# A change to a kernel

A Trainium2 kernel in raw Bass. Each change is traced through the code before it is run; then its result is given, and at the end why.

## The inputs

From the reference program:

~~~python
kernel_name = 'mk_gnn_preln_d1_gnn_r64_1d95f7'
_drawn_inputs = setup_inputs
def setup_inputs(seed: int=0):
    np.random.seed(seed)
    _w = jnp.asarray
    def _rec_inputs():
        import jax
        import jax.numpy as jnp
        _gk = jax.random.key(seed)
        x = -0.0009044 + 1 * jax.random.normal(jax.random.fold_in(_gk, 1), (100000, 32), jnp.float32)
        src = jax.random.randint(jax.random.fold_in(_gk, 2), (25000,), 0, 100000, jnp.int32)
        dst = jnp.minimum((100000 * jax.random.uniform(jax.random.fold_in(_gk, 3), (25000,)) ** 2.0).astype(jnp.int32), 99999)
        _o = jnp.argsort(dst, stable=True)
        src = src[_o]
        dst = dst[_o]
        edge_attr3_2x32 = -8.16379e-05 + 0.999858 * jax.random.normal(jax.random.fold_in(_gk, 12), (25000, 2, 32), jnp.float32)
        return (x, src, dst, edge_attr3_2x32)
    x, src, dst, edge_attr3_2x32 = _rec_inputs()
    def _L0_gnn_setup():
        import jax, jax.numpy as jnp
        import numpy as np
        N = 50000
        E = 25000
        H = 2
        F = 32
        IN = 32
        OUT = 32
        NEG_SLOPE = 0.2
        key = jax.random.key(seed)
        ks = jax.random.split(key, 11)
        s = 0.1
        return {'feat': jax.random.normal(ks[0], (N, IN), jnp.float32), 'r_feat': jax.random.normal(ks[1], (E, H, F), jnp.float32), 'src': jax.random.randint(ks[2], (E,), 0, N), 'dst': jax.random.randint(ks[3], (E,), 0, N), 'W1': jax.random.normal(ks[4], (IN, OUT), jnp.float32) * s, 'b1': jnp.zeros((OUT,), jnp.float32), 'W2s': jax.random.normal(ks[5], (IN, H * F), jnp.float32) * s, 'b2s': jnp.zeros((H * F,), jnp.float32), 'W2d': jax.random.normal(ks[6], (IN, H * F), jnp.float32) * s, 'b2d': jnp.zeros((H * F,), jnp.float32), 'attn': jax.random.normal(ks[7], (1, H, F), jnp.float32) * s}
    _L0_gnn_all = _L0_gnn_setup()
    _L0_gnn_in = {k: v for k, v in _L0_gnn_all.items() if k in ('W1', 'b1', 'W2s', 'b2s', 'W2d', 'b2d', 'attn')}
    del _L0_gnn_all
    return {'x': x, 'src': src, 'dst': dst, 'edge_attr3_2x32': edge_attr3_2x32, 'L0_gnn_W1': _L0_gnn_in['W1'], 'L0_gnn_b1': _L0_gnn_in['b1'], 'L0_gnn_W2s': _L0_gnn_in['W2s'], 'L0_gnn_b2s': _L0_gnn_in['b2s'], 'L0_gnn_W2d': _L0_gnn_in['W2d'], 'L0_gnn_b2d': _L0_gnn_in['b2d'], 'L0_gnn_attn': _L0_gnn_in['attn']}
def setup_inputs(seed=0):
    import zlib
    import numpy as np
    out = dict(_drawn_inputs(seed))
    spreads = {'L0_gnn_b1': (0.0, 0.1), 'L0_gnn_b2s': (0.0, 0.8), 'L0_gnn_b2d': (0.0, 0.8)}
    factors = {'edge_attr3_2x32': 8.0, 'L0_gnn_W2s': 8.0, 'L0_gnn_W2d': 8.0, 'L0_gnn_attn': 8.0}
    for name, (base, spread) in spreads.items():
        noise = np.random.default_rng([zlib.crc32(name.encode()), seed]).standard_normal(out[name].shape)
        drawn = base * np.exp(spread * noise) if base else spread * noise
        out[name] = jnp.asarray(drawn.astype(out[name].dtype))
    for name, factor in factors.items():
        out[name] = (out[name] * factor).astype(out[name].dtype)
    return out
~~~

## The kernel

This version passes the check below. Parts that the changes do not touch are left out, as marked.

~~~python
import concourse.bass as bass
from concourse import mybir
from contextlib import ExitStack
def gnn_kernel(nc, x, src, dst, edge_attr, W1, b1, W2s, b2s, W2d, b2d, attn, out):
    fp32, bf16, i32 = mybir.dt.float32, mybir.dt.bfloat16, mybir.dt.int32
    ALU, ACT, AX = mybir.AluOpType, mybir.ActivationFunctionType, mybir.AxisListType
    ds = bass.ds
    N, F = x.shape
    E, H, _ = edge_attr.shape
    HF = H * F
    P = 128
    G = P // F
    EPS, SLOPE = 1e-5, 0.2
    BIG = 1.5e38
    NOWHERE = 2 * N
    EP = 128
    C = -(-E // EP)
    CA = 64
    COLS = (CA, C - CA)
    COL0 = (0, CA)
    EDGE0 = (0, EP * CA)
    EXT0 = (0, CA + 2)
    CB = COLS[1]
    LASTROW = E - EDGE0[1] - (EP - 1) * CB
    PADS = CB - LASTROW
    EA = 112
    EARLY = 4
    SINGLE = 7
    SINGLE0 = C - SINGLE
    AT_ONCE = 4
    STORED = 4
    STORED_AT_ONCE = 6
    assert C % G == 0 and CA % G == 0 and 0 < LASTROW <= CB and EARLY <= G
    def block_cols(k):
        return slice(COL0[k], COL0[k] + COLS[k])
    def groups_of(c, sizes, total):
        out_ = []
        for n in sizes:
            out_.append((c, n))
            c += n
        assert sum(sizes) == total and all(n % G == 0 for n in sizes)
        return tuple(out_)
    def units_of(n):
        return tuple((c, min(2 * G, n - c)) for c in range(0, n, 2 * G))
    NC = 16
    GA = CA // NC
    GROUPS = groups_of(0, [NC] * GA, CA) + groups_of(CA, [NC] * (CB // NC - 1) + [12, CB % NC + 4], CB)
    NG = len(GROUPS)
    UNITS = [units_of(n) for _, n in GROUPS]
    FIRST = [sum(len(u) for u in UNITS[:g]) for g in range(NG + 1)]
# ... lines 51 to 58 left out
    def third_with(g):
        t = g - GA
        return t if 0 <= t < T3[0] else None
    def rows_before(g):
        return FIRST3[min(max(g - GA, 0), T3[0])]
    PIECE = 2500
    PIECES = E // PIECE
    KEY = 1 << 15
    assert PIECES * PIECE == E and EP * C < KEY
    PN = 125
    PA = 112
    NN = N // PN
    U = 4 * G
    MU = 4
    MN = MU * U
    NU = NN // U
    CHUNKS = tuple((u, min(MU, NU - u)) for u in range(0, NU, MU))
    M = len(CHUNKS)
    XB = 3
    assert N == PN * NN and NN == NU * U
    MBEFORE = 2
    assert M - MBEFORE <= NG - 2
    x_n = x.rearrange("(p n) f -> p n f", p=PN)
    out_n = out.rearrange("(p n) f -> p n f", p=PN)
    BIAS_STEPS = 9
    WEIGHT_DMAS = 16 * 7
    r_e = edge_attr.rearrange("e h f -> e (h f)")
    ctx = ExitStack()
    with ctx:
        def sb(name, shape, dt=fp32):
            return ctx.enter_context(nc.sbuf_tensor(name, shape, dt))
        def pb(name):
            return ctx.enter_context(nc.psum_tensor(name, [P, 512], fp32))
        def sem(name):
            return ctx.enter_context(nc.semaphore(name))
        def flat(v):
            return v.rearrange("p a b -> p (a b)")
        def over(v, w=F):
            return v.rearrange("p (a b) -> p a b", b=1).to_broadcast([*v.shape, w])
        ident = sb("ident", [P, P])
        w2s_blocks = sb("w2s_blocks", [P, G * HF])
        w2d_blocks = sb("w2d_blocks", [P, G * HF])
        w1_blocks = sb("w1_blocks", [P, G * F])
        w_all = [sb(f"w_all{i}", [P, w.shape[1]]) for i, w in enumerate((W2s, W2d, W1))]
        ones = sb("ones", [P, P], bf16)
        BIAS = {"b2s": (0, G * HF), "b2sd": (G * HF, 2 * G * HF), "b1": (2 * G * HF, 2 * G * HF + G * F)}
        NB = 2 * G * HF + G * F
        PARTS = (0, 32, 64)
        bias_parts = sb("bias_parts", [P, NB], bf16)
        attn_all = sb("attn_all", [P, HF])
        eps = sb("eps", [P, 1])
        ones_col = sb("ones_col", [P, 1])
        src_idx = sb("src_idx", [EP, C], i32)
        dst_idx = sb("dst_idx", [EP, C], i32)
        dst_ext = sb("dst_ext", [EP, C + 4], i32)
        dst_f = sb("dst_f", [EP, C + 4])
        cont = sb("cont", [EP, C])
        cnext = sb("cnext", [EP, C])
        last = sb("last", [EP, C])
        head = sb("head", [EP, C])
        tail_f = sb("tail_f", [EP, C])
        reset = sb("reset", [EP, C])
        reset_next = sb("reset_next", [EP, C])
        reset_head = sb("reset_head", [EP, C])
        reset_tail = sb("reset_tail", [EP, C])
        close = sb("close", [EP, C])
        cont_in = sb("cont_in", [EP, C])
        scat_idx = sb("scat_idx", [EP, C], i32)
        single_idx = sb("single_idx", [1, EP * SINGLE], i32)
        fix_f = sb("fix_f", [EP, 2])
        fix_idx = sb("fix_idx", [EP, 2], i32)
        whole = sb("whole", [EP, 4, F])
        whole_row = sb("whole_row", [F, 4, EP])
        reset_row = sb("reset_row", [F, 4, EP])
        border = sb("border", [EP, 1], i32)
        border_f = sb("border_f", [EP, 1])
        mask = sb("mask", [EP, CA])
        state = sb("state", [H, 6])
        downs = sb("downs", [EP, 1])
        unsorted = sb("unsorted", [1, 1], i32)
        er = sb("er", [EP, C, HF])
        ends = sb("ends", [EP, 2, C, F])
        base = ends[:, 1, :, :]
# ... lines 142 to 147 left out
        hte = [sb(f"hte{i}", [P, 4 * EP]) for i in (0, 1)]
# ... lines 149 to 170 left out
        fix_in = sb("fix_in", [EP, F])
        fix_t = sb("fix_t", [F, EP])
        fix_rows = [sb(f"fix_rows{k}", [EP, F]) for k in (0, 1)]
        col_place = sb("col_place", [EP, 1], i32)
        col_src = sb("col_src", [EP, 1], i32)
        col_dst = sb("col_dst", [EP, 1], i32)
        col_attr = sb("col_attr", [EP, HF])
        cont_f = [sb(f"cont_f{b}", [EP, F, max(N3)]) for b in (0, 1)]
        ut = sb("ut", [P, 2 * EP])
        xce_flat = xce[:].rearrange("p s c f -> p (s c f)")
        sqe_flat = sqe[:].rearrange("p s c f -> p (s c f)")
        bias = xce_flat[:, 0:NB]
        b2d_row = xce_flat[:, NB:NB + G * HF]
        bias_rest = sqe_flat[:, 0:NB]
        bias_part = flat(leak[:])[:, 0:3 * NB // 2].bitcast(bf16).rearrange("p (a b) -> p a b", a=3)
        ends_flat = ends[:].rearrange("p s c f -> p (s c f)")
        others = ends_flat[:, 0:PIECE].bitcast(i32)
        others_key = ends_flat[:, PIECE:2 * PIECE]
        others_no = ends_flat[:, 2 * PIECE:3 * PIECE]
# ... lines 190 to 195 left out
        def last_part(k):
            at, n = [COL0[k] * F], N3[k]
            def reuse(a, b):
                v = ends_flat[:, at[0]:at[0] + a * b].rearrange("p (a b) -> p a b", b=b)
                at[0] += a * b
                assert at[0] <= (COL0[k] + COLS[k]) * F
                return v
            return reuse(n * H, F), [reuse(F, n), reuse(F, n)], reuse(F, n), [reuse(n, F), reuse(n, F)]
        z, run_of, closed_of, run_t = zip(*(last_part(k) for k in (0, 1)))
        def f_by_c(v, n):
            return flat(v)[:, 0:F * n].rearrange("p (f c) -> p f c", c=n)
        def block_of(t):
            return (0, t) if t < T3[0] else (1, t - T3[0])
# ... lines 209 to 217 left out
        def in_psum(n, parts=EP):
            at = few[0]
            few[0] += n
            assert few[0] <= 512
            return ps_few[0:parts, at:at + n]
# ... lines 223 to 232 left out
        src_sorted = nc.dram_tensor("src_sorted", [EP * C, 1], i32, kind="Internal").ap()
        dst_sorted = nc.dram_tensor("dst_sorted", [EP * C, 1], i32, kind="Internal").ap()
        src_single = nc.dram_tensor("src_single", [EP * SINGLE, 1], i32, kind="Internal").ap()
        scat_single = nc.dram_tensor("scat_single", [EP * STORED, 1], i32, kind="Internal").ap()
        attr_sorted = nc.dram_tensor("attr_sorted", [EP * C, HF], fp32, kind="Internal").ap()
        s_src = [sem(f"s_src{k}") for k in (0, 1)]
# ... lines 239 to 242 left out
        s_w = sem("s_w")
        s_attr = [sem(f"s_attr{k}") for k in (0, 1)]
        s_ident = sem("s_ident")
        s_const = sem("s_const")
        s_blocks = sem("s_blocks")
        s_load = [sem(f"s_load{b}") for b in range(XB)]
        s_store = [sem(f"s_store{b}") for b in range(XB)]
        s_early = sem("s_early")
        s_sorted = sem("s_sorted")
        s_single = sem("s_single")
        s_single_idx = sem("s_single_idx")
        s_again = sem("s_again")
        s_flag0 = sem("s_flag0")
        s_downs = sem("s_downs")
        s_down = sem("s_down")
        s_flag = sem("s_flag")
        s_iota = sem("s_iota")
        s_others = sem("s_others")
        s_prep = sem("s_prep")
        s_differ = sem("s_differ")
        s_count = sem("s_count")
# ... lines 264 to 330 left out
        s_scat = sem("s_scat")
        s_single_scat = sem("s_single_scat")
# ... lines 333 to 348 left out
        def biased(which):
            c0, c1 = BIAS[which]
            return bias_parts[:, c0:c1]
        def rows_full(k):
            return ((0, EP, CA),) if k == 0 else ((0, EA, CB), (EA, EP - 1, CB), (EP - 1, EP, LASTROW))
        def gathered(g):
            c0, n = GROUPS[g]
            early = EARLY if g == 0 else 0
            single = SINGLE if g == NG - 1 else 0
            return 16 * (2 * (n - early) - single)
        IDX_DMAS = (1, 3 + (PADS > 0))
        def load_indices(engine, k, tile, of, done):
            c0 = COL0[k]
            for p0, p1, n in rows_full(k):
                e0 = EDGE0[k] + p0 * COLS[k]
                engine.dma_start(tile[p0:p1, c0:c0 + n],
                                 of[e0:e0 + (p1 - p0 - 1) * COLS[k] + n].rearrange("(p c) -> p c", c=n)).then_inc(done[k], 16)
            if k == 1 and PADS:
                engine.dma_start(tile[EP - 1:EP, C - PADS:C], of[0:PADS].rearrange("(p c) -> p c", p=1)).then_inc(done[k], 16)
        EXT_DMAS = 6
        def here_of(v, k):
            return v[:, EXT0[k] + 1:EXT0[k] + 1 + COLS[k]]
        def prev_of(v, k):
            return v[:, EXT0[k]:EXT0[k] + COLS[k]]
        def next_of(v, k):
            return v[:, EXT0[k] + 2:EXT0[k] + 2 + COLS[k]]
        def move(engine, m, out_of_x):
            u, n = CHUNKS[m]
            for p0, p1 in ((0, PA), (PA, PN)):
                here = xm[m % XB][p0:p1, 0:n * U, :]
                there = slice(u * U, (u + n) * U)
                if out_of_x:
                    engine.dma_start(here, x_n[p0:p1, there, :]).then_inc(s_load[m % XB], 16)
                else:
                    engine.dma_start(out_n[p0:p1, there, :], here).then_inc(s_store[m % XB], 16)
        block = ctx.enter_context(nc.Block(no_gpsimd_drain=True))
        @block.sync
        def _(sp):
            load_indices(sp, 0, dst_idx, dst, s_dst)
            sp.wait_ge(s_pads, 1)
            one_row = lambda a, b: dst[a:b].rearrange("(p c) -> p c", p=1)
            sp.dma_start(dst_ext[0:1, 1:CA + 2], one_row(0, CA + 1)).then_inc(s_ext, 16)
            for k, p0, p1 in ((0, 1, EA + 1), (0, EA + 1, EP), (1, 0, EA), (1, EA, EP - 1)):
                n = COLS[k]
                sp.dma_start(dst_ext[p0:p1, EXT0[k]:EXT0[k] + n + 2],
                             bass.AP(tensor=dst.tensor, offset=dst.offset + EDGE0[k] + p0 * n - 1, ap=[[n, p1 - p0], [1, n + 2]])
                             ).then_inc(s_ext, 16)
            sp.dma_start(dst_ext[EP - 1:EP, EXT0[1]:EXT0[1] + LASTROW + 1], one_row(E - LASTROW - 1, E)).then_inc(s_ext, 16)
            sp.dma_start(border[:], dst[EDGE0[1] - 1:EDGE0[1]].rearrange("(a c) -> a c", a=1).to_broadcast([EP, 1])
                         ).then_inc(s_border, 16)
            def load_attr(k):
                for p0, p1, n in rows_full(k):
                    e0 = EDGE0[k] + p0 * COLS[k]
                    sp.dma_start(er[p0:p1, COL0[k]:COL0[k] + n, :],
                                 r_e[e0:e0 + (p1 - p0 - 1) * COLS[k] + n, :].rearrange("(p c) j -> p c j", c=n)
                                 ).then_inc(s_attr[k], 16)
                if k == 1 and PADS:
                    sp.dma_start(er[EP - 1:EP, C - PADS:C, :], r_e[0:PADS, :].rearrange("(p c) j -> p c j", p=1)
                                 ).then_inc(s_attr[1], 16)
            sp.wait_ge(s_w, WEIGHT_DMAS)
            move(sp, 0, True)
            load_indices(sp, 1, dst_idx, dst, s_dst)
            load_attr(0)
            for m in range(1, XB):
                move(sp, m, True)
            load_attr(1)
            sp.wait_ge(s_single_idx, 32)
            for q in range(EP // AT_ONCE):
                n = AT_ONCE * SINGLE
                _, nodes = nc.values_load_multi_w_load_instructions(
                    single_idx[0:1, q * n:(q + 1) * n], engines=[mybir.EngineType.SP], min_val=0, max_val=N - 1,
                    skip_runtime_bounds_check_because="src has nodes of x")
                for i, v in enumerate(nodes):
                    p, j = q * AT_ONCE + i // SINGLE, SINGLE0 + i % SINGLE
                    sp.dma_start(ends[p:p + 1, 0, j, :], x[ds(v, 1), :]).then_inc(s_single, 16)
            sp.wait_ge(s_row, 1)
            sp.dma_start(scat_single.rearrange("(p c) w -> p (c w)", c=STORED), scat_idx[:, 0:STORED]).then_inc(s_single_idx, 16)
            sp.wait_ge(s_single_idx, 48)
            sp.dma_start(single_idx[0:1, 0:EP * STORED], scat_single.rearrange("(a p) w -> a (p w)", a=1)).then_inc(s_single_idx, 16)
            sp.wait_ge(s_single_idx, 64)
            for b in range(XB):
                sp.wait_ge(s_store[b], 32 * len(range(b, M, XB)))
            for p0 in range(0, EP, STORED_AT_ONCE):
                e0, e1 = p0 * STORED, min(p0 + STORED_AT_ONCE, EP) * STORED
                _, nodes = nc.values_load_multi_w_load_instructions(
                    single_idx[0:1, e0:e1], engines=[mybir.EngineType.SP], min_val=0, max_val=N - 1,
                    skip_runtime_bounds_check_because="a DMA to NOWHERE is skipped")
                for i, v in enumerate(nodes):
                    p, j = p0 + i // STORED, i % STORED
                    sp.dma_start(out[ds(v, 1), :], base[p:p + 1, j, :], bounds_check="skip_entire_dma").then_inc(s_single_scat, 16)
            sp.wait_ge(s_single_scat, 16 * EP * STORED)
        @block.gpsimd
        def _(pool):
            nc.gpsimd.memset(ident[:], 0.0).then_inc(s_ident, 1)
            pool.wait_ge(s_ident, 1)
            nc.gpsimd.affine_select(out=ident[:], in_=ident[:], compare_op=ALU.not_equal, fill=1.0, base=0,
                                    pattern=[[-1, P]], channel_multiplier=1).then_inc(s_ident, 1)
            def gather(j, done):
                for side, idx in ((0, src_idx), (1, dst_idx)):
                    if side == 0 and j >= SINGLE0:
                        continue
                    nc.gpsimd.indirect_dma_start(
                        ends[:, side, j, :], None, x,
                        bass.IndirectOffsetOnAxis(ap=idx[:, j:j + 1], axis=0)).then_inc(done, 16)
            pool.wait_ge(s_src[0], 16 * IDX_DMAS[0])
            pool.wait_ge(s_dst[0], 16 * IDX_DMAS[0])
            for j in range(EARLY):
                gather(j, s_early)
            pool.wait_ge(s_flag, 1)
            flag = pool.value_load(unsorted[0:1, 0:1], min_val=0, max_val=1)
            with pool.If(flag != 0):
                pool.wait_ge(s_early, 32 * EARLY)
                pool.wait_ge(s_src[1], 16 * IDX_DMAS[1])
                pool.wait_ge(s_dst[1], 16 * IDX_DMAS[1])
                for k in (0, 1):
                    nc.gpsimd.iota(iota_i[:, block_cols(k)], pattern=[[1, COLS[k]]], base=EDGE0[k], channel_multiplier=COLS[k]
                                   ).then_inc(s_iota, 1)
                nc.gpsimd.iota(iota_o, pattern=[[1, PIECE]], base=0, channel_multiplier=0).then_inc(s_iota, 1)
                with pool.Fori(0, PIECES) as j:
                    nc.gpsimd.dma_start(others, dst[ds(j * PIECE, PIECE)].rearrange("(a c) -> a c", a=1).to_broadcast([EP, PIECE])
                                        ).then_inc(s_others, 16)
                    pool.wait_ge(s_piece, j + 1)
                    pool.sem_inc(s_go, 1)
                with pool.Fori(0, C) as c:
                    pool.wait_ge(s_col, 4 * c + 4)
                    pool.sem_inc(s_go, 1)
                    for sorted_, col in ((src_sorted, col_src[:]), (dst_sorted, col_dst[:]), (attr_sorted, col_attr[:])):
                        nc.gpsimd.indirect_dma_start(sorted_, bass.IndirectOffsetOnAxis(ap=col_place[:], axis=0), col, None,
                                                     bounds_check=EP * C - 1, oob_is_err=False).then_inc(s_colscat, 16)
                pool.wait_ge(s_colscat, 3 * 16 * C)
                for k in (0, 1):
                    rows_of = lambda v: v[EDGE0[k]:EDGE0[k] + EP * COLS[k], :].rearrange("(p c) w -> p (c w)", p=EP)
                    nc.gpsimd.dma_start(src_idx[:, block_cols(k)], rows_of(src_sorted)).then_inc(s_reload, 16)
                    nc.gpsimd.dma_start(flat(er[:, block_cols(k), :]), rows_of(attr_sorted)).then_inc(s_reload, 16)
                one = lambda a, b: dst_sorted[a:b, :].rearrange("(p c) w -> p (c w)", p=1)
                nc.gpsimd.dma_start(dst_ext[0:1, 1:CA + 2], one(0, CA + 1)).then_inc(s_reload, 16)
                for k, p0 in ((0, 1), (1, 0)):
                    n = COLS[k]
                    nc.gpsimd.dma_start(dst_ext[p0:p0 + EP - 1, EXT0[k]:EXT0[k] + n + 2],
                                        bass.AP(tensor=dst_sorted.tensor, offset=dst_sorted.offset + EDGE0[k] + p0 * n - 1,
                                                ap=[[n, EP - 1], [1, n + 2]])).then_inc(s_reload, 16)
                nc.gpsimd.dma_start(dst_ext[EP - 1:EP, EXT0[1]:EXT0[1] + CB + 1], one(EP * C - CB - 1, EP * C)).then_inc(s_reload, 16)
                nc.gpsimd.dma_start(border[:], bass.AP(tensor=dst_sorted.tensor, offset=dst_sorted.offset + EDGE0[1] - 1,
                                                       ap=[[0, EP], [1, 1]])).then_inc(s_reload, 16)
                pool.wait_ge(s_resort, 2)
                for j in range(EARLY):
                    gather(j, s_again)
                pool.wait_ge(s_again, 32 * EARLY)
            for g, (c0, n) in enumerate(GROUPS):
                if g == GA:
                    pool.wait_ge(s_src[1], 16 * IDX_DMAS[1])
                    pool.wait_ge(s_dst[1], 16 * IDX_DMAS[1])
                for j in range(c0, c0 + n):
                    if j >= EARLY:
                        gather(j, s_gather[g])
            for b in range(XB):
                pool.wait_ge(s_store[b], 32 * len(range(b, M, XB)))
            def store_rows(idx, of):
                nc.gpsimd.indirect_dma_start(out, bass.IndirectOffsetOnAxis(ap=idx, axis=0), of, None,
                                             bounds_check=N - 1, oob_is_err=False).then_inc(s_scat, 16)
            for t, (c0, n) in enumerate(GROUPS3):
                k, _ = block_of(t)
                if t in (T0[1], NG3 - 1):
                    f = 0 if t == T0[1] else 1
                    pool.wait_ge(s_fixs, f + 1)
                    store_rows(fix_idx[:, f:f + 1], fix_rows[f][:])
                for i, (c, m) in enumerate(UNITS3[t]):
                    pool.wait_ge(s_row, FIRST3[t] + i + 1)
                    for j in range(max(c0 + c, STORED), c0 + c + m):
                        store_rows(scat_idx[:, j:j + 1], base[:, j, :])
            pool.wait_ge(s_scat, 16 * (C - STORED + 2))
        @block.scalar
        def _(act):
            load_indices(act, 0, src_idx, src, s_src)
            for dest, w in zip(w_all, (W2s, W2d, W1)):
                act.dma_start(dest[:], bass.AP(tensor=w.tensor, offset=w.offset, ap=[[0, G], [w.shape[1], F], [1, w.shape[1]]])
                              ).then_inc(s_w, 16)
            for dest, v in ((bias[:, 0:G * HF], b2s), (b2d_row, b2d), (bias[:, 2 * G * HF:NB], b1)):
                m = v.shape[0]
                act.dma_start(dest, bass.AP(tensor=v.tensor, offset=v.offset, ap=[[0, EP], [0, G], [1, m]])).then_inc(s_w, 16)
            act.dma_start(attn_all[:], attn.rearrange("a h f -> a (h f)").to_broadcast([P, HF])).then_inc(s_w, 16)
            load_indices(act, 1, src_idx, src, s_src)
            act.wait_ge(s_sorted, 1)
            act.wait_ge(s_src[1], 16 * IDX_DMAS[1])
            act.dma_start(src_single.rearrange("(p c) w -> p (c w)", c=SINGLE), src_idx[:, SINGLE0:C]).then_inc(s_single_idx, 16)
            act.wait_ge(s_single_idx, 16)
            act.dma_start(single_idx[0:1, 0:EP * SINGLE], src_single.rearrange("(a p) w -> a (p w)", a=1)).then_inc(s_single_idx, 16)
            act.wait_ge(s_const, 1)
            act.wait_ge(s_w, WEIGHT_DMAS)
            for dest, w in zip((w2s_blocks, w2d_blocks, w1_blocks), w_all):
                m = w.shape[1]
                for c in range(G):
                    nc.scalar.activation(dest[c * F:(c + 1) * F, c * m:(c + 1) * m], w[c * F:(c + 1) * F, :], ACT.Copy
                                         ).then_inc(s_blocks, 1)
            def node_square(m):
                n = CHUNKS[m][1] * U
                act.wait_ge(s_mcent, m + 1)
                nc.scalar.activation(sqm[:, 0:n, :], xcm[:, 0:n, :], ACT.Square).then_inc(s_msq, 1)
            def node_sqrt(m):
                n = CHUNKS[m][1] * U
                act.wait_ge(s_mvar, m + 1)
                nc.scalar.activation(stdm[:, 0:n], varm[:, 0:n], ACT.Sqrt, scale=1.0 / F, bias=eps[0:PN, :]).then_inc(s_mstd, 1)
            def node_relu(m):
                u0, n = CHUNKS[m]
                for u in range(u0, u0 + n):
                    act.wait_ge(s_tm, u + 1)
                    if u > 1:
                        act.wait_ge(s_om, u - 1)
                    nc.scalar.activation(htm[u % 2][:], ps_tm[:, 0:4 * PN], ACT.Relu).then_inc(s_htm, 1)
            def edge_relu(g, i):
                c, n = UNITS[g][i]
                q = FIRST[g] + i
                act.wait_ge(s_te, q + 1)
                if q > 1:
                    act.wait_ge(s_b, q - 1)
                nc.scalar.activation(hte[q % 2][:, 0:n // G * 2 * EP], ps_te[:, 0:n // G * 2 * EP], ACT.Relu).then_inc(s_hte, 1)
            def edge_small(g, i):
                c, n = UNITS[g][i]
                q = FIRST[g] + i
                act.wait_ge(s_s, q + 1)
                if q:
                    act.wait_ge(s_leak, q)
                nc.scalar.activation(small_s[:, 0:n * HF], ps_s[0:EP, 0:n * HF], ACT.Copy, scale=SLOPE).then_inc(s_small, 1)
            def node_store(m):
                act.wait_ge(s_done, CHUNKS[m][0] + CHUNKS[m][1])
                move(act, m, False)
            def node_load(m):
                act.wait_ge(s_store[m % XB], 32 * (m // XB))
                move(act, m, True)
# ... lines 578 to 585 left out
            def softmax_exp(k):
                for h in range(H):
                    act.wait_ge(s_less, H * k + h + 1)
                    p = prob[:, h, block_cols(k)]
                    nc.scalar.activation(p, p, ACT.Exp).then_inc(s_exp, 1)
            def third_exp(t):
                k, _ = block_of(t)
                c0, n = GROUPS3[t]
                if t > 1:
                    act.wait_ge(s_run, t - 1)
                nc.scalar.activation(
                    f_by_c(cont_f[t % 2][:], n),
                    cont_in[:, c0:c0 + n].rearrange("p (a c) -> p a c", a=1).to_broadcast([EP, F, n]),
                    ACT.Copy).then_inc(s_contf, 1)
                act.wait_ge(s_z, t + 1)
                nc.scalar.activation(z[k], z[k], ACT.Exp).then_inc(s_ez, 1)
            def third_rows(t):
                k, u = block_of(t)
                act.wait_ge(s_run, t + 1)
                if t > 1:
                    act.wait_ge(s_tu, FIRST3[t - 1])
                nc.scalar.activation(run_t[k][u % 2], run_of[k][u % 2].rearrange("p f c -> p c f"), ACT.Copy).then_inc(s_runt, 1)
                for i, (c, m) in enumerate(UNITS3[t]):
                    q = FIRST3[t] + i
                    act.wait_ge(s_tu, q + 1)
                    if q:
                        act.wait_ge(s_ou, q)
                    nc.scalar.activation(ut[:, 0:m // G * EP], ps_te[:, 0:m // G * EP], ACT.Copy).then_inc(s_ut, 1)
            for g, (c0, n) in enumerate(GROUPS):
                m = MBEFORE + g
                t = third_with(g)
                act.wait_ge(s_ecent, g + 1)
                nc.scalar.activation(sqe[:, :, 0:n, :], xce[:, :, 0:n, :], ACT.Square).then_inc(s_esq, 1)
                act.wait_ge(s_evar, g + 1)
                nc.scalar.activation(stde[:, 0:2 * n], vare[:, 0:2 * n], ACT.Sqrt, scale=1.0 / F, bias=eps[0:EP, :]).then_inc(s_estd, 1)
                if m - 1 < M:
                    node_store(m - 1)
                if m < M:
                    node_square(m)
                if t is not None:
                    third_exp(t)
                edge_relu(g, 0)
                if m < M:
                    node_sqrt(m)
                for i in range(1, len(UNITS[g])):
                    edge_relu(g, i)
                for i in range(len(UNITS[g])):
# ... lines 633 to 651 left out
        def _(pe):
            pe.wait_ge(s_downs, 1)
            nc.tensor.matmul(ps_te[0:1, 0:1], downs[:], ones_col[0:EP, :], start=True, stop=True).then_inc(s_down, 1)
            pe.wait_ge(s_ident, 2)
            def node_units(m):
                u0, n = CHUNKS[m]
                pe.wait_ge(s_mnorm, m + 1)
                def transposes(u):
                    if u > 0:
                        pe.wait_ge(s_htm, u)
                    for g in range(4):
                        a = (u - u0) * U + g * G
                        t = nc.tensor.transpose(ps_tm[:, g * PN:(g + 1) * PN], flat(xcm[:, a:a + G, :]), ident[0:PN, 0:PN])
                    t.then_inc(s_tm, 1)
# ... lines 666 to 686 left out
            def edge_transposes(g, i):
                c, n = UNITS[g][i]
                q = FIRST[g] + i
                if q:
                    pe.wait_ge(s_hte, q)
                for a in range(n // G):
                    for side in (0, 1):
                        o = 2 * a + side
                        t = nc.tensor.transpose(ps_te[:, o * EP:(o + 1) * EP],
                                                flat(xce[:, side, c + a * G:c + (a + 1) * G, :]), ident[0:EP, 0:EP])
                t.then_inc(s_te, 1)
            def softmax_rows(k):
                c0, c1 = COL0[k], COL0[k] + COLS[k] - 1
                for r, (left, right) in enumerate(((left_max, right_max), (left_sum, right_sum))):
                    e, w = 12 * k + 6 * r, 6 * k + 3 * r + 1
                    pe.wait_ge(s_ends, e + 2)
                    nc.tensor.transpose(ps_tm[0:H, 0:EP], fwd[:, :, c1], ident[0:EP, 0:EP]).then_inc(s_rowt, 1)
                    pe.wait_ge(s_ends, e + 4)
                    nc.tensor.transpose(ps_en[0:H, 0:EP], bwd[:, :, c0], ident[0:EP, 0:EP]).then_inc(s_rowt, 1)
                    pe.wait_ge(s_ends, e + 5)
                    nc.tensor.transpose(ps_s[0:EP, 0:H], left[0:H, 0:EP], ident[0:H, 0:H])
                    pe.wait_ge(s_ends, e + 6)
                    nc.tensor.transpose(ps_s[0:EP, H:2 * H], right[0:H, 1:EP + 1], ident[0:H, 0:H]).then_inc(s_rowt, 1)
            def third(t):
                k, u = block_of(t)
# ... lines 712 to 727 left out
            def fix(k):
                last_run = run_of[k][(T3[k] - 1) % 2][:, :, N3[k] - 1]
                nc.tensor.transpose(ps_tm[0:F, 0:EP], last_run, ident[0:EP, 0:EP]).then_inc(s_fixt, 1)
                pe.wait_ge(s_fix, 3 * k + 1)
                nc.tensor.transpose(ps_tm[0:EP, P:P + F], left_sum[:, 0:EP], ident[0:F, 0:F]).then_inc(s_fixt, 1)
                pe.wait_ge(s_fix, 3 * k + 2)
                nc.tensor.transpose(ps_tm[0:F, 2 * P:2 * P + EP], fix_in[:], ident[0:EP, 0:EP]).then_inc(s_fixt, 1)
                pe.wait_ge(s_fix, 3 * k + 3)
                nc.tensor.matmul(ps_tm[0:EP, 3 * P:3 * P + F], fix_t[:], w1_blocks[0:F, 0:F], start=True, stop=True).then_inc(s_fixt, 1)
            for g, (c0, n_all) in enumerate(GROUPS):
                if g == NG - 1:
# ... lines 739 to 741 left out
                for i, (c, n) in enumerate(UNITS[g]):
# ... lines 743 to 751 left out
                    def products(ps, m, which, factors):
                        for a in range(n // G):
                            o = ps[0:EP, a * G * m:(a + 1) * G * m]
                            nc.tensor.matmul(o, ones[:, 0:EP], biased(which), start=True, stop=False)
                            for f, (rows_t, w) in enumerate(factors):
                                mm = nc.tensor.matmul(o, rows_t[a], w[:], start=False, stop=f == len(factors) - 1)
                        return mm
                    products(ps_s, HF, "b2sd", ((hs, w2s_blocks), (hd, w2d_blocks))).then_inc(s_s, 1)
                    if q:
                        pe.wait_ge(s_er, q)
                    products(ps_en, HF, "b2s", ((hs, w2s_blocks),)).then_inc(s_en, 1)
                    if q:
                        pe.wait_ge(s_base, q)
# ... lines 765 to 778 left out
            pe.wait_ge(s_state, 5)
            nc.tensor.transpose(ps_s[0:EP, 0:H], right_max[0:H, 0:EP], ident[0:H, 0:H]).then_inc(s_kappa, 1)
            pe.wait_ge(s_bw, 1)
            for c in range(CA):
# ... lines 783 to 788 left out
        def _(dve):
            V = nc.vector
            V.memset(dst_ext[0:1, 0:1], NOWHERE)
            V.memset(dst_ext[96:EP, EXT0[1] + LASTROW:C + 4], NOWHERE).then_inc(s_pads, 1)
            V.memset(ones_col[:], 1.0)
            V.memset(eps[:], EPS)
# ... lines 795 to 809 left out
            dve.wait_ge(s_down, 1)
            V.tensor_scalar(unsorted[:], ps_te[0:1, 0:1], 1.0, None, ALU.min).then_inc(s_flag, 1)
            dve.wait_ge(s_flag, 1)
            flag = dve.value_load(unsorted[0:1, 0:1], min_val=0, max_val=1)
            with dve.If(flag != 0):
                for k in (0, 1):
                    dve.wait_ge(s_attr[k], 16 * IDX_DMAS[k])
                dve.wait_ge(s_border, 16)
                dve.wait_ge(s_iota, 3)
# ... lines 819 to 830 left out
                with V.Fori(0, PIECES) as j:
                    dve.wait_ge(s_others, 16 * j + 16)
                    V.tensor_scalar(others_key, others, float(KEY), None, ALU.mult).then_inc(s_prep, 1)
                    with V.Fori(0, C) as c:
                        dve.wait_ge(s_prep, len(prep) + 1 + 2 * j)
# ... lines 836 to 838 left out
                        V.tensor_scalar(differ, differ, own_no[:, ds(c, 1)], None, ALU.is_lt, ALU.add,
                                        accum_out=smaller[:, ds(c, 1)]).then_inc(s_count, 1)
                        dve.wait_ge(s_count, j * C + c + 1)
                    V.tensor_tensor(place, place, smaller, ALU.add).then_inc(s_prep, 1)
                    dve.wait_ge(s_prep, len(prep) + 2 + 2 * j)
                    V.tensor_scalar(own_no, own_no, -float(PIECE), None, ALU.add).then_inc(s_piece, 1)
                    dve.wait_ge(s_piece, j + 1)
                V.tensor_copy(place_i, place).then_inc(s_place, 1)
                dve.wait_ge(s_place, 1)
                with V.Fori(0, C) as c:
                    for to, of in ((col_place, place_i), (col_src, src_idx), (col_dst, own_dst)):
                        V.tensor_copy(to[:], of[:, ds(c, 1)]).then_inc(s_col, 1)
                    V.tensor_copy(col_attr[:], er[:, ds(c, 1), :].rearrange("p a j -> p (a j)")).then_inc(s_col, 1)
                    dve.wait_ge(s_colscat, 48 * c + 48)
                dve.wait_ge(s_reload, 16 * 9)
                for k in (0, 1):
                    V.tensor_scalar(dst_idx[:, block_cols(k)], here_of(dst_ext, k), float(N - 1), None, ALU.min
                                    ).then_inc(s_resort, 1)
                dve.wait_ge(s_again, 32 * EARLY)
            count = [0]
            def step(ins):
                count[0] += 1
                ins.then_inc(s_setup, 1)
                dve.wait_ge(s_setup, count[0])
            dve.wait_ge(s_border, 16)
            V.tensor_copy(border_f[:], border[:]).then_inc(s_sorted, 1)
            dve.wait_ge(s_sorted, 1)
            step(V.tensor_copy(dst_f[:], dst_ext[:]))
            here, prev, following = ([of(dst_f, k) for k in (0, 1)] for of in (here_of, prev_of, next_of))
            real, keep, moved = reset[:], reset_head[:], reset_tail[:]
            both = [block_cols(k) for k in (0, 1)]
            step(V.tensor_scalar(mask[:], here[0], border_f[:], None, ALU.is_equal))
            for k, b in enumerate(both):
                step(V.tensor_scalar(real[:, b], here[k], float(N), None, ALU.is_lt))
# ... lines 873 to 877 left out
            for k, b in enumerate(both):
                step(V.tensor_tensor_scan(head[:, b], cont[:, b], cont[:, b], 1.0, ALU.mult, ALU.mult))
                step(V.tensor_tensor_scan(tail_f[:, b][:, ::-1], cnext[:, b][:, ::-1], cnext[:, b][:, ::-1], 1.0, ALU.mult, ALU.mult))
                c0, c1 = b.start, b.stop - 1
                V.tensor_copy(whole[:, 2 * k, :], head[:, c1:c1 + 1].to_broadcast([EP, F])).then_inc(s_whole, 1)
                V.tensor_copy(whole[:, 2 * k + 1, :], tail_f[:, c0:c0 + 1].to_broadcast([EP, F])).then_inc(s_whole, 1)
            step(V.tensor_copy(cont_in[:], cont[:]))
            for k, b in enumerate(both):
                step(V.memset(cont_in[:, b].rearrange("p (a c) -> p a c", c=N3[k])[:, :, 0], 0.0))
            step(V.tensor_tensor(close[:], last[:], head[:], ALU.mult))
            step(V.tensor_tensor(keep, last[:], close[:], ALU.subtract))
            for k, b in enumerate(both):
                step(V.scalar_tensor_tensor(moved[:, b], here[k], float(NOWHERE), keep[:, b], ALU.subtract, ALU.mult))
            step(V.tensor_scalar(scat_idx[:], moved, float(NOWHERE), None, ALU.add))
            for k, b in enumerate(both):
                step(V.scalar_tensor_tensor(moved[:, b], here[k], float(NOWHERE), close[:, b], ALU.subtract, ALU.mult))
                step(V.reduce_sum(fix_f[:, k:k + 1], moved[:, b], AX.X))
            step(V.tensor_scalar(fix_idx[:], fix_f[:], float(NOWHERE), None, ALU.add))
            step(V.tensor_scalar(reset[:], cont[:], -1.0, BIG, ALU.add, ALU.mult))
            step(V.tensor_scalar(reset_next[:], cnext[:], -1.0, BIG, ALU.add, ALU.mult))
            step(V.tensor_scalar(reset_head[:], head[:], -1.0, BIG, ALU.add, ALU.mult))
            step(V.tensor_scalar(reset_tail[:], tail_f[:], -1.0, BIG, ALU.add, ALU.mult))
            dve.wait_ge(s_rowt, 1)
            step(V.tensor_copy(whole_row[:].rearrange("f w p -> f (w p)"), ps_te[0:F, 0:4 * EP]))
            step(V.tensor_scalar(reset_row[:], whole_row[:], -1.0, BIG, ALU.add, ALU.mult))
            steps = [0]
            def split(ins):
                steps[0] += 1
                ins.then_inc(s_bias, 1)
                dve.wait_ge(s_bias, steps[0])
            dve.wait_ge(s_w, WEIGHT_DMAS)
            step(V.tensor_copy(attn_ps, attn_all[0:EP, :]))
            c0, c1 = BIAS["b2sd"]
# ... lines 911 to 935 left out
            def node_adds(m):
                u0, n = CHUNKS[m]
                for u in range(u0, u0 + n):
                    o = flat(xm[m % XB][:, (u - u0) * U:(u - u0 + 1) * U, :])
                    dve.wait_ge(s_om, u + 1)
                    V.tensor_tensor(o, ps_om[u % 2][0:PN, :], o, ALU.add).then_inc(s_done, 1)
                    yield
# ... lines 943 to 948 left out
            def edge_norm(g):
# ... lines 950 to 957 left out
                if g in (0, GA):
                    k = 0 if g == 0 else 1
                    dve.wait_ge(s_attr[k], 16 * IDX_DMAS[k])
                dve.wait_ge(s_gather[g], gathered(g))
                if g == NG - 1:
                    dve.wait_ge(s_single, 16 * EP * SINGLE)
                V.reduce_sum(by_side(sume), a, AX.X).then_inc(s_esum, 1)
                dve.wait_ge(s_esum, t)
# ... lines 966 to 975 left out
            def edge_unit(g, i):
                c, m = UNITS[g][i]
                q = FIRST[g] + i
                cols = slice(GROUPS[g][0] + c, GROUPS[g][0] + c + m)
                dve.wait_ge(s_small, q + 1)
                V.tensor_tensor(flat(leak[:, c:c + m, :]), ps_s[0:EP, 0:m * HF], small_s[:, 0:m * HF], ALU.max).then_inc(s_leak, 1)
                dve.wait_ge(s_en, q + 1)
                V.tensor_tensor(flat(er[:, cols, :]), ps_en[0:EP, 0:m * HF], flat(er[:, cols, :]), ALU.mult).then_inc(s_er, 1)
                dve.wait_ge(s_b, q + 1)
                V.tensor_tensor(flat(base[:, cols, :]), ps_b[0:EP, 0:m * F], flat(base[:, cols, :]), ALU.add).then_inc(s_base, 1)
            def edge_score(g, i):
                c, m = UNITS[g][i]
# ... lines 988 to 1004 left out
            def softmax(k):
                cols, n = block_cols(k), COLS[k]
                dve.wait_ge(s_score, FIRST[(GA, NG)[k]])
                def less(h):
                    dve.wait_ge(s_right, 2 * H * k + h + 1)
                    V.tensor_tensor(prob[:, h, cols], score[:, h, cols], full[:, h, cols], ALU.subtract).then_inc(s_less, 1)
                if k:
                    step(V.tensor_copy(left_max[0:H, 0:1], left_max[0:H, EP:EP + 1]))
                for r, (values, first, from_before, from_behind, from_left, from_right, row_flags, left, right, op, row_op) in enumerate((
# ... lines 1014 to 1049 left out
                    if r == 0:
                        less(H - 1)
                        if k:
                            V.tensor_tensor(state[:, 1:2], left_max[0:H, 0:1], right_max[0:H, 0:1], ALU.max).then_inc(s_between, 1)
                            dve.wait_ge(s_between, 1)
                            V.tensor_tensor(state[:, 2:3], left_max[0:H, 0:1], state[:, 1:2], ALU.subtract).then_inc(s_between, 1)
# ... lines 1056 to 1130 left out
            def fix(k):
                dve.wait_ge(s_fixt, 4 * k + 1)
                V.tensor_tensor_scan(left_sum[:, 1:EP + 1], whole_row[:, 2 * k, :], ps_tm[0:F, 0:EP],
                                     left_sum[:, 0:1] if k else 0.0, ALU.mult, ALU.add).then_inc(s_fix, 1)
                dve.wait_ge(s_fixt, 4 * k + 2)
                dve.wait_ge(s_fsum, T0[k] + T3[k])
                V.tensor_tensor(fix_in[:], ps_tm[0:EP, P:P + F], closed_sum[:, k, :], ALU.add).then_inc(s_fix, 1)
                dve.wait_ge(s_fixt, 4 * k + 3)
                V.tensor_copy(fix_t[:], ps_tm[0:F, 2 * P:2 * P + EP]).then_inc(s_fix, 1)
                dve.wait_ge(s_fixt, 4 * k + 4)
                V.tensor_tensor(fix_rows[k][:], ps_tm[0:EP, 3 * P:3 * P + F], fix_base[:, k, :], ALU.add).then_inc(s_fixs, 1)
# ... lines 1142 to 1176 left out
            def share(ins):
                shares[0] += 1
                ins.then_inc(s_state, 1)
                dve.wait_ge(s_state, shares[0])
# ... lines 1181 to 1205 left out
_INS = ["x", "src", "dst", "edge_attr3_2x32", "L0_gnn_W1", "L0_gnn_b1", "L0_gnn_W2s", "L0_gnn_b2s",
        "L0_gnn_W2d", "L0_gnn_b2d", "L0_gnn_attn"]
def kernel(**inputs):
# ... lines 1209 to 1214 left out
    for name in _INS:
        a = _np.ascontiguousarray(inputs[name])
        arrays[f"in_{name}_dram"] = a
        args.append(nc.dram_tensor(f"in_{name}_dram", a.shape, _mybir.dt.from_np(a.dtype), kind="ExternalInput").ap())
    shape = inputs["x"].shape
    out = nc.dram_tensor("out_0_dram", shape, _mybir.dt.float32, kind="ExternalOutput").ap()
# ... lines 1221 to 1224 left out
~~~

## The check

Each version is built for the chip and then run in the instruction-level simulator with its race detector on. The run must end, and the outputs must be finite and agree with the reference within bounds. A version can fail by a data race, a semaphore race, a deadlock, NaN or inf, wrong values, a read of memory that it has not written, or a refusal by the build. The simulator fills memory that was never written with NaN and refuses most reads of bytes that still belong to an earlier tile.

## Change 1, to the kernel above

~~~diff
--- before.py
+++ after.py
@@ -25,11 +25,13 @@
     PADS = CB - LASTROW
     EA = 112
     EARLY = 4
-    SINGLE = 7
+    SINGLE = 9
     SINGLE0 = C - SINGLE
-    AT_ONCE = 4
-    STORED = 4
-    STORED_AT_ONCE = 6
+    AT_ONCE = 32
+    STORED = 5
+    STORED_AT_ONCE = 32
+    ROW_BYTES = 4 * F
+    POOL0 = STORED
     assert C % G == 0 and CA % G == 0 and 0 < LASTROW <= CB and EARLY <= G
     def block_cols(k):
         return slice(COL0[k], COL0[k] + COLS[k])
@@ -78,6 +80,9 @@
     assert N == PN * NN and NN == NU * U
     MBEFORE = 2
     assert M - MBEFORE <= NG - 2
+    u8 = mybir.dt.uint8
+    x_bytes = x.rearrange("n f -> (n f)").bitcast(u8)
+    out_bytes = out.rearrange("n f -> (n f)").bitcast(u8)
     x_n = x.rearrange("(p n) f -> p n f", p=PN)
     out_n = out.rearrange("(p n) f -> p n f", p=PN)
     BIAS_STEPS = 9
@@ -99,13 +104,11 @@
         w2s_blocks = sb("w2s_blocks", [P, G * HF])
         w2d_blocks = sb("w2d_blocks", [P, G * HF])
         w1_blocks = sb("w1_blocks", [P, G * F])
-        w_all = [sb(f"w_all{i}", [P, w.shape[1]]) for i, w in enumerate((W2s, W2d, W1))]
         ones = sb("ones", [P, P], bf16)
         BIAS = {"b2s": (0, G * HF), "b2sd": (G * HF, 2 * G * HF), "b1": (2 * G * HF, 2 * G * HF + G * F)}
         NB = 2 * G * HF + G * F
         PARTS = (0, 32, 64)
         bias_parts = sb("bias_parts", [P, NB], bf16)
-        attn_all = sb("attn_all", [P, HF])
         eps = sb("eps", [P, 1])
         ones_col = sb("ones_col", [P, 1])
         src_idx = sb("src_idx", [EP, C], i32)
@@ -125,6 +128,8 @@
         cont_in = sb("cont_in", [EP, C])
         scat_idx = sb("scat_idx", [EP, C], i32)
         single_idx = sb("single_idx", [1, EP * SINGLE], i32)
+        src_far = sb("src_far", [EP, SINGLE], i32)
+        scat_far = sb("scat_far", [EP, POOL0], i32)
         fix_f = sb("fix_f", [EP, 2])
         fix_idx = sb("fix_idx", [EP, 2], i32)
         whole = sb("whole", [EP, 4, F])
@@ -177,6 +182,8 @@
         col_attr = sb("col_attr", [EP, HF])
         cont_f = [sb(f"cont_f{b}", [EP, F, max(N3)]) for b in (0, 1)]
         ut = sb("ut", [P, 2 * EP])
+        w_all = [hte[0][:, a:b] for a, b in ((0, HF), (HF, 2 * HF), (2 * HF, 2 * HF + F))]
+        attn_all = hte[0][:, 2 * HF + F:3 * HF + F]
         xce_flat = xce[:].rearrange("p s c f -> p (s c f)")
         sqe_flat = sqe[:].rearrange("p s c f -> p (s c f)")
         bias = xce_flat[:, 0:NB]
@@ -251,6 +258,7 @@
         s_sorted = sem("s_sorted")
         s_single = sem("s_single")
         s_single_idx = sem("s_single_idx")
+        s_far = sem("s_far")
         s_again = sem("s_again")
         s_flag0 = sem("s_flag0")
         s_downs = sem("s_downs")
@@ -413,29 +421,30 @@
                 move(sp, m, True)
             load_attr(1)
             sp.wait_ge(s_single_idx, 32)
-            for q in range(EP // AT_ONCE):
-                n = AT_ONCE * SINGLE
+            for e0 in range(0, EP * SINGLE, AT_ONCE):
+                e1 = min(e0 + AT_ONCE, EP * SINGLE)
                 _, nodes = nc.values_load_multi_w_load_instructions(
-                    single_idx[0:1, q * n:(q + 1) * n], engines=[mybir.EngineType.SP], min_val=0, max_val=N - 1,
+                    single_idx[0:1, e0:e1], engines=[mybir.EngineType.SP], min_val=0, max_val=(N - 1) * ROW_BYTES,
                     skip_runtime_bounds_check_because="src has nodes of x")
-                for i, v in enumerate(nodes):
-                    p, j = q * AT_ONCE + i // SINGLE, SINGLE0 + i % SINGLE
-                    sp.dma_start(ends[p:p + 1, 0, j, :], x[ds(v, 1), :]).then_inc(s_single, 16)
+                for e, v in enumerate(nodes, e0):
+                    p, j = e // SINGLE, SINGLE0 + e % SINGLE
+                    sp.dma_start(ends[p:p + 1, 0, j, :].bitcast(u8), x_bytes[ds(v, ROW_BYTES)]).then_inc(s_single, 16)
             sp.wait_ge(s_row, 1)
-            sp.dma_start(scat_single.rearrange("(p c) w -> p (c w)", c=STORED), scat_idx[:, 0:STORED]).then_inc(s_single_idx, 16)
+            sp.dma_start(scat_single.rearrange("(p c) w -> p (c w)", c=STORED), scat_far[:, 0:STORED]).then_inc(s_single_idx, 16)
             sp.wait_ge(s_single_idx, 48)
             sp.dma_start(single_idx[0:1, 0:EP * STORED], scat_single.rearrange("(a p) w -> a (p w)", a=1)).then_inc(s_single_idx, 16)
             sp.wait_ge(s_single_idx, 64)
             for b in range(XB):
                 sp.wait_ge(s_store[b], 32 * len(range(b, M, XB)))
-            for p0 in range(0, EP, STORED_AT_ONCE):
-                e0, e1 = p0 * STORED, min(p0 + STORED_AT_ONCE, EP) * STORED
+            for e0 in range(0, EP * STORED, STORED_AT_ONCE):
+                e1 = min(e0 + STORED_AT_ONCE, EP * STORED)
                 _, nodes = nc.values_load_multi_w_load_instructions(
-                    single_idx[0:1, e0:e1], engines=[mybir.EngineType.SP], min_val=0, max_val=N - 1,
+                    single_idx[0:1, e0:e1], engines=[mybir.EngineType.SP], min_val=0, max_val=(N - 1) * ROW_BYTES,
                     skip_runtime_bounds_check_because="a DMA to NOWHERE is skipped")
-                for i, v in enumerate(nodes):
-                    p, j = p0 + i // STORED, i % STORED
-                    sp.dma_start(out[ds(v, 1), :], base[p:p + 1, j, :], bounds_check="skip_entire_dma").then_inc(s_single_scat, 16)
+                for e, v in enumerate(nodes, e0):
+                    p, j = e // STORED, e % STORED
+                    sp.dma_start(out_bytes[ds(v, ROW_BYTES)], base[p:p + 1, j, :].bitcast(u8), bounds_check="skip_entire_dma"
+                                 ).then_inc(s_single_scat, 16)
             sp.wait_ge(s_single_scat, 16 * EP * STORED)
         @block.gpsimd
         def _(pool):
@@ -514,23 +523,22 @@
                     store_rows(fix_idx[:, f:f + 1], fix_rows[f][:])
                 for i, (c, m) in enumerate(UNITS3[t]):
                     pool.wait_ge(s_row, FIRST3[t] + i + 1)
-                    for j in range(max(c0 + c, STORED), c0 + c + m):
+                    for j in range(max(c0 + c, POOL0), c0 + c + m):
                         store_rows(scat_idx[:, j:j + 1], base[:, j, :])
-            pool.wait_ge(s_scat, 16 * (C - STORED + 2))
+            pool.wait_ge(s_scat, 16 * (C - POOL0 + 2))
         @block.scalar
         def _(act):
             load_indices(act, 0, src_idx, src, s_src)
             for dest, w in zip(w_all, (W2s, W2d, W1)):
-                act.dma_start(dest[:], bass.AP(tensor=w.tensor, offset=w.offset, ap=[[0, G], [w.shape[1], F], [1, w.shape[1]]])
+                act.dma_start(dest, bass.AP(tensor=w.tensor, offset=w.offset, ap=[[0, G], [w.shape[1], F], [1, w.shape[1]]])
                               ).then_inc(s_w, 16)
             for dest, v in ((bias[:, 0:G * HF], b2s), (b2d_row, b2d), (bias[:, 2 * G * HF:NB], b1)):
                 m = v.shape[0]
                 act.dma_start(dest, bass.AP(tensor=v.tensor, offset=v.offset, ap=[[0, EP], [0, G], [1, m]])).then_inc(s_w, 16)
-            act.dma_start(attn_all[:], attn.rearrange("a h f -> a (h f)").to_broadcast([P, HF])).then_inc(s_w, 16)
+            act.dma_start(attn_all, attn.rearrange("a h f -> a (h f)").to_broadcast([P, HF])).then_inc(s_w, 16)
             load_indices(act, 1, src_idx, src, s_src)
-            act.wait_ge(s_sorted, 1)
-            act.wait_ge(s_src[1], 16 * IDX_DMAS[1])
-            act.dma_start(src_single.rearrange("(p c) w -> p (c w)", c=SINGLE), src_idx[:, SINGLE0:C]).then_inc(s_single_idx, 16)
+            act.wait_ge(s_far, 1)
+            act.dma_start(src_single.rearrange("(p c) w -> p (c w)", c=SINGLE), src_far[:]).then_inc(s_single_idx, 16)
             act.wait_ge(s_single_idx, 16)
             act.dma_start(single_idx[0:1, 0:EP * SINGLE], src_single.rearrange("(a p) w -> a (p w)", a=1)).then_inc(s_single_idx, 16)
             act.wait_ge(s_const, 1)
@@ -614,13 +622,14 @@
             for g, (c0, n) in enumerate(GROUPS):
                 m = MBEFORE + g
                 t = third_with(g)
+                if m == M:
+                    node_store(m - 1)
                 act.wait_ge(s_ecent, g + 1)
                 nc.scalar.activation(sqe[:, :, 0:n, :], xce[:, :, 0:n, :], ACT.Square).then_inc(s_esq, 1)
                 act.wait_ge(s_evar, g + 1)
                 nc.scalar.activation(stde[:, 0:2 * n], vare[:, 0:2 * n], ACT.Sqrt, scale=1.0 / F, bias=eps[0:EP, :]).then_inc(s_estd, 1)
-                if m - 1 < M:
+                if m < M:
                     node_store(m - 1)
-                if m < M:
                     node_square(m)
                 if t is not None:
                     third_exp(t)
@@ -860,6 +869,8 @@
                 count[0] += 1
                 ins.then_inc(s_setup, 1)
                 dve.wait_ge(s_setup, count[0])
+            dve.wait_ge(s_src[1], 16 * IDX_DMAS[1])
+            V.tensor_scalar(src_far[:], src_idx[:, SINGLE0:C], float(ROW_BYTES), None, ALU.mult).then_inc(s_far, 1)
             dve.wait_ge(s_border, 16)
             V.tensor_copy(border_f[:], border[:]).then_inc(s_sorted, 1)
             dve.wait_ge(s_sorted, 1)
@@ -889,6 +900,7 @@
             for k, b in enumerate(both):
                 step(V.scalar_tensor_tensor(moved[:, b], here[k], float(NOWHERE), keep[:, b], ALU.subtract, ALU.mult))
             step(V.tensor_scalar(scat_idx[:], moved, float(NOWHERE), None, ALU.add))
+            step(V.tensor_scalar(scat_far[:], moved[:, 0:POOL0], float(NOWHERE), float(ROW_BYTES), ALU.add, ALU.mult))
             for k, b in enumerate(both):
                 step(V.scalar_tensor_tensor(moved[:, b], here[k], float(NOWHERE), close[:, b], ALU.subtract, ALU.mult))
                 step(V.reduce_sum(fix_f[:, k:k + 1], moved[:, b], AX.X))
~~~

### Trace

1. Hunks in order.
- Constants: `SINGLE` 7→9, `AT_ONCE` 32, `STORED` 4→5, `STORED_AT_ONCE` 32; new `ROW_BYTES`, `POOL0`.
- `x_bytes`, `out_bytes`: flat uint8 views of x and out.
- `w_all` and `attn_all` lose their buffers and become views of `hte[0]`.
- New `src_far` [128, 9], `scat_far` [128, 5], semaphore `s_far`; `single_idx` becomes [1, 1152].
- SP: row loads and stores use byte offsets; the scatter list comes from `scat_far`.
- Pool: stores start at column `POOL0`; the final count changes.
- ACT: loads go to the views; the list for single loads comes from `src_far` after `s_far`.
- ACT loop: the last `node_store` moves to the top of its trip.
- DVE: one `tensor_scalar` makes `src_far`, one makes `scat_far`.

2. Sizes. E = 25000 and EP = 128 give C = 196, CB = 132, LASTROW = 25000 − 8192 − 127·132 = 44, PADS = 88. F = 32, G = 4, `ROW_BYTES` = 128. `SINGLE0` goes from 189 to 187.

3. Which group holds column 187? The line is `GROUPS = groups_of(0, [NC] * GA, CA) + groups_of(CA, [NC] * (CB // NC - 1) + [12, CB % NC + 4], CB)`. GA = 4 gives four groups of 16 at 0, 16, 32, 48. CB//16 = 8, so seven groups of 16 follow, at 64, 80, ..., 160. Then come 12 columns at 176 and 132 % 16 + 4 = 8 columns at 188. NG = 13. Group 11 is columns 176..187 and group 12 is 188..195. With `SINGLE` = 7 the single columns 189..195 lay wholly in group 12; nine of them cannot fit in its 8 columns.

4. Do the gather counts still agree? `gathered(g)` returns `16 * (2 * (n - early) - single)`, with `single = SINGLE if g == NG - 1 else 0`; the diff leaves it alone. The Pool skips with `if side == 0 and j >= SINGLE0: continue`. The passing code: group 12 issues 8 dst and one src (column 188), 9·16 = 144, and 16·(16 − 7) = 144, so the count is per group on `s_gather[g]`.
First trip now: group 0 issues columns 4..15, 24 gathers, 384; wanted 16·2·12 = 384. Middle trip: group 6 issues 32 gathers, 512; wanted 512. Group 11: columns 176..186 give 22 gathers, column 187 only its dst one, 23 in all, 368. Wanted: 16·24 = 384. Group 12: 8 dst gathers, 128; wanted 16·(16 − 9) = 112.

5. Can anything else supply the missing 16 on `s_gather[11]`? Column 187's source row is fetched by SP into `ends[p:p + 1, 0, j, :]` with `.then_inc(s_single, 16)`, another semaphore. The Pool's loop increments `s_gather[g]` only through `gather(j, s_gather[g])` for the group's own columns. The definition of `s_gather` is left out, but the per-group arithmetic of step 4 leaves no shared count that would fit. So `dve.wait_ge(s_gather[g], gathered(g))` at g = 11 waits for 384 while the count stays at 368.

6. Who is behind that wait? It stands in `edge_norm`, before `V.reduce_sum(by_side(sume), a, AX.X)`. The DVE's stream stops there, so ACT's wait `act.wait_ge(s_ecent, g + 1)` for g = 11 can never be met, nor can the later row counts `s_row` that the Pool's stores await. This is a stall on every schedule.

7. A second fault sits behind it. At g = 12 a wait of 112 can be met before all eight increments of 16 have fully arrived, so dst columns might be read before they have landed; the Trainium skill's DMA page says completion is known only at the full count. Likewise `s_single` is awaited only at g = NG − 1, though group 11 would read column 187's source row. Both are possible races, but the DVE never gets past g = 11.

8. Are the byte offsets exact? The Trainium skill's VectorE page says integers are converted to fp32, exact only below 2^24. `src_far` reaches 99999·128 = 12,799,872, under 16,777,216. `scat_far` reaches 200000·128 = 25,600,000, above it, but that is a small integer times a power of two, which fp32 holds exactly. Real offsets end at 12,799,872 + 128 = the size of out in bytes, and the NOWHERE offset lies outside, to be skipped.

9. Do the new views race with `hte[0]`? The columns used are 2·64 + 32 + 64 = 224 of 512. The weights are read by ACT before its loop reaches `edge_relu`, the first later writer: those reads raise `s_blocks`, PE waits on it before the transposes that raise `s_te`, and `edge_relu` waits on `s_te`. `attn_all` is read on DVE by `step(V.tensor_copy(attn_ps, attn_all[0:EP, :]))`, which waits for completion before edge units can be normalised; the chain to PE's transposes runs through printed and unprinted lines (`edge_norm` is partly left out). Their writers all count into `s_w`, awaited at `WEIGHT_DMAS` = 112 for seven loads. No fault found.

10. Are `src_far` and `scat_far` written before use? `s_far` follows the former's writer and ACT waits on it. The writer waits `s_src[1]`; block 1 columns 187..195 come from these loads, or from the re-sort earlier on DVE, after `s_reload`. `scat_far` is completed by `step`, well before `s_row` reaches 1. It reads `moved` before the second loop overwrites it. Closed.

11. Byte DMAs: the destination `ends[p:p + 1, 0, j, :].bitcast(u8)` is [1, 128] while `x_bytes[ds(v, ROW_BYTES)]` is [128]. Whether the builder accepts this rank difference, or 32 values loaded at once into registers, the printed lines do not show; the Trainium skill does not say. This remains a small chance of a refusal.

12. Stores: SP covers columns 0..4 with 640 DMAs, Pool 5..195 plus two fixes; `16 * (C - POOL0 + 2)` = 16·193 and 191 + 2 = 193. Counts agree. SP's lists: 1152/32 = 36 trips, the last at 1120..1151.

13. The moved `node_store`: M = 13 chunks (NU = 50, by fours), so m == M at g = 11. ACT then awaits `s_done` 50 before the square of group 11. Whether DVE finishes chunk 12's adds before it needs that square depends on unseen lines; it lands at the same group as the stall anyway.

14. Weighing: the deficit at group 11 (368 against 384) is certain on every schedule and met before the loose waits of group 12. A rank refusal at build is only a possibility. The forecast is a hang with DVE at `s_gather[11]`.

Verdict before the run: it deadlocks (chance of passing: 3 in 100).

### Result

The version deadlocked.

~~~text
DeadlockException: Deadlock detected!
simulate(): machine quiescent with 22 timeline(s) still parked — deadlock:
  core 0 I-10979: parked on SemWait { wait: SyncWait { sync_type: semaphore, id: 157, ant_name: Some("s_gather11"), wait_mode: sem_ge_imm, wait_value: Some(384), wait_reg: None }, receive_overhead_ns: 7 }
  core 0 I-11582: parked on SemWait { wait: SyncWait { sync_type: semaphore, id: 97, ant_name: Some("barrier_Pool_Activation_PE_DVE_SP_release"), wait_mode: sem_ge_imm, wait_value: Some(1), wait_reg: None }, receive_overhead_ns: 0 }
[cut]
~~~

## Trying a fix

Step 4 found it: `s_gather11` is awaited at 384, while group 11 issues 23 gathers, 368. Step 7's slips, 112 against 128 and the late `s_single` wait, share the cause: single columns now start in group 11. Both waits must follow `SINGLE0`, keeping the nine columns.

~~~diff
--- before.py
+++ after.py
@@ -363,5 +363,5 @@
             c0, n = GROUPS[g]
             early = EARLY if g == 0 else 0
-            single = SINGLE if g == NG - 1 else 0
+            single = min(n, max(0, c0 + n - SINGLE0))
             return 16 * (2 * (n - early) - single)
         IDX_DMAS = (1, 3 + (PADS > 0))
@@ -972,5 +972,5 @@
                     dve.wait_ge(s_attr[k], 16 * IDX_DMAS[k])
                 dve.wait_ge(s_gather[g], gathered(g))
-                if g == NG - 1:
+                if sum(GROUPS[g]) > SINGLE0:
                     dve.wait_ge(s_single, 16 * EP * SINGLE)
                 V.reduce_sum(by_side(sume), a, AX.X).then_inc(s_esum, 1)
~~~

Groups 11 and 12 now await 368 and 128, exactly what the Pool issues, and earlier groups keep their counts. `s_single` is awaited at 18432 from group 11 on; SP's row loads need nothing from that group, so no cycle arises. The run reached group 11, so the build accepted the byte DMAs. Left are the moved `node_store`, the reused `hte[0]` and the stores past fp32's 2^24, which that stall may have hidden. Chance of passing: 85 in 100.

The patched version passed the check.

The run confirms both patched waits together: the counts match what the Pool issues and group 11 waits for SP's rows; neither hunk was tested alone, and the patched version was not run on a chip. The fault is cured and all nine columns kept. Given up is an overlap: group 11 awaits all 1152 row loads, though its column 187 needs 128. Resizing the last two entries of `GROUPS` is another place, untested.

## Why change 1 failed

A wait on a group's semaphore has to ask for what that group's own DMAs add, and a reader of SP's rows has to await `s_single`. The rule comes from the code's counting: `if side == 0 and j >= SINGLE0` skips by column, while `single = SINGLE if g == NG - 1 else 0` subtracts by group. Before the change, `SINGLE = 7` kept the two in step; nothing asserts that limit.

A chip would hang too (not run): the missing increment is never issued, and each gather adds only the 16 of its own `.then_inc(done, 16)`.

The trace in hindsight. The forecast was right, by the true cause. Steps 3 and 4 decided it.

The message settles step 5's doubt about the left-out definition of `s_gather`: there is one semaphore per group. The build went through, so step 11's refusal is out. The patched version keeps the byte views, the `hte[0]` views and the moved `node_store`, which answers steps 9 and 13 for the simulator only; both rested partly on left-out lines, as did step 6's path to `s_ecent`.

Step 7's second fault, the loose wait of group 12 and column 187 read before `s_single`, was not reached in the failing run. The patched version mends both sides of it, so no run showed either race by itself.

To carry over. When a constant that moves columns from one DMA issuer to another grows, recount issued and awaited increments for each group, and check that every group that holds a moved column has its expected count reduced and is read only after a wait for the new issuer's DMAs.
